# A change to a kernel

A Trainium2 kernel in raw Bass. Each change is traced through the code before it is run; then its result is given, and at the end why.

## The inputs

From the reference program:

~~~python
kernel_name = 'mk_vit_tower_cls_d1_tok_img512_r4_8c1fb7'
~~~

The reference program's inputs, by name, type and shape:

~~~text
x: float32 [32, 1, 128, 128]
cls_tok: float32 [1, 1, 128]
L0_tok_W1_w: float32 [128, 256]
L0_tok_W1_b: float32 [128]
L0_tok_W1_sw: float32 [128, 256]
L0_tok_W1_sb: float32 [128]
L0_tok_W2_w: float32 [128, 256]
L0_tok_W2_b: float32 [128]
L0_tok_W2_sw: float32 [128, 256]
L0_tok_W2_sb: float32 [128]
L0_tok_W3_w: float32 [128, 128]
L0_tok_W3_b: float32 [128]
L0_tok_eps_in1: float32 [256]
L0_tok_eps_out1: float32 [128]
L0_tok_eps_in2: float32 [256]
L0_tok_eps_out2: float32 [128]
L0_attn_Wq: float32 [128, 128]
L0_attn_bq: float32 [128]
L0_attn_Wk: float32 [128, 128]
L0_attn_bk: float32 [128]
L0_attn_Wv: float32 [128, 128]
L0_attn_bv: float32 [128]
L0_attn_Wo: float32 [128, 128]
L0_attn_bo: float32 [128]
L0_attn_rel_k: float32 [137, 16]
L0_attn_rel_v: float32 [137, 16]
L0_ffn_Wr: float32 [8, 128]
L0_ffn_br: float32 [8]
L0_ffn_W1: float32 [8, 128, 256]
L0_ffn_b1: float32 [8, 256]
L0_ffn_W2: float32 [8, 256, 128]
L0_ffn_b2: float32 [8, 128]
~~~

## The kernel

This version passes the check below. Parts that the changes do not touch are left out, as marked.

~~~python
from contextlib import ExitStack
import numpy as np
import concourse.bass as bass
from concourse import mybir
ALU = mybir.AluOpType
ACT = mybir.ActivationFunctionType
AX_X = mybir.AxisListType.X
F32 = mybir.dt.float32
F32R = mybir.dt.float32r
P = 128
IMG = 32
NPATCH = 64
PAIRS = IMG // 2
TOK = IMG * NPATCH
C = 128
PIX = 256
H, HD = 8, 16
PJ = H // 2
QC = NPATCH + 1
E = 8
FH = 256
BLK = 512
NBLK = TOK // BLK
TPB = BLK // P
MAX_REL = 68
SCALE = 1.0 / float(np.sqrt(C))
EPS = 1e-5
ALL = TOK + IMG
NT = PAIRS + 1
FB = ALL // 5
K_ID, K_PE, K_E8, K_VM, K_E8T = 0, 128, 256, 384, 512
K_PM, K_HP, K_KP, K_PR, K_PRIO = 640, 644, 646, 648, 664
K_ALL = 672
V_B1, V_SB1, V_EO1, V_B2, V_SB2, V_EO2, V_BQ, V_BK, V_BV, V_FB1 = 0, 1, 2, 3, 4, 5, 6, 7, 8, 9
NVEC = V_FB1 + E * FH // P
# ... lines 36 to 42 stand in the diff
    c = np.arange(P)[None, :]
    k = np.zeros((P, K_ALL), np.float32)
    k[:, K_ID:K_ID + P] = p == c
    pos = np.arange(NPATCH, dtype=np.float32)[:, None]
    div = np.exp(np.arange(0, C, 2, dtype=np.float32) * np.float32(-np.log(10000.0) / C))
    ang = pos * div
    pe = np.stack([np.sin(ang), np.cos(ang)], axis=-1).reshape(NPATCH, C)
    k[:, K_PE:K_PE + C] = np.concatenate([pe, pe], axis=0)
    k[:, K_E8:K_E8 + P] = p // HD == c % H
    k[:, K_VM:K_VM + P] = p % 2 == (c // HD) % 2
    k[:, K_E8T:K_E8T + P] = p % H == c // HD
    k[:, K_PM:K_PM + PJ] = p // 32 == np.arange(PJ)
    k[:, K_HP:K_HP + 2] = (p // HD) % 2 == np.arange(2)
    k[:, K_KP:K_KP + 2] = p % 2 == np.arange(2)
    k[:, K_PR:K_PR + PAIRS] = p // H == np.arange(PAIRS)
    k[:, K_PRIO:K_PRIO + E] = E - np.arange(E)[None, :]
    return k
def vit_kernel(nc, consts, x, cls_tok, W1_w, W1_b, W1_sw, W1_sb, W2_w, W2_b, W2_sw, W2_sb, W3_w, W3_b,
               eps_in1, eps_out1, eps_in2, eps_out2, Wq, bq, Wk, bk, Wv, bv, Wo, bo, rel_k, rel_v,
               Wr, br, fW1, fb1, fW2, fb2, out):
    with ExitStack() as ctx:
# ... lines 64 to 67 left out
        bank = [ctx.enter_context(nc.psum_tensor(f"bank{i}", [P, 512], F32)) for i in range(8)]
        kc = sb("kc", K_ALL)
        ident = kc[:, K_ID:K_ID + P]
        region_c = sb("region_c", PJ * IMG * QC)
        PT = region_c[:, :].rearrange("p (j b q) -> p j b q", j=PJ, b=IMG)
# ... lines 73 to 76 left out
        QP = region_d[:, 0:PJ * TOK].rearrange("p (j b q) -> p j b q", j=PJ, b=IMG)
        QPf = region_d[:, 0:PJ * TOK].rearrange("p (j t) -> p j t", j=PJ)
        HB = region_d[:, :].rearrange("p (u s t) -> p u s t", u=2, s=2)
        pc_rep = region_d[:, 0:TOK].rearrange("p (r h d) -> p r h d", r=PAIRS, h=H)
# ... lines 81 to 85 left out
        rvd = region_d[:, 3072:3072 + QC * HD].rearrange("p (q d) -> p q d", q=QC)
# ... lines 87 to 96 left out
        OT = xnT
        OTc = sb("OTc", IMG)
        vbd = sb("vbd", IMG * C)
        VBD = vbd[:, :].rearrange("p (b c) -> p b c", b=IMG)
        RVBD = sb("RVBD", QC * 32)
        RV = RVBD[:, :].rearrange("p (q s d) -> p q s d", q=QC, s=2)
# ... lines 103 to 135 left out
        clsv = sb("clsv", 8)
        kcq = sb("kcq", NPATCH)
        vcq = sb("vcq", NPATCH)
        Sc = sb("Sc", PAIRS * H)
        Sct = sb("Sct", PAIRS * H)
        cx = sb("cx", 2 * QC)
        p0d = sb("p0d", 4 * NPATCH)
        sml = sb("sml", 16)
        p0x = sb("p0x", IMG)
        ptt = sb("ptt", NPATCH)
# ... lines 146 to 149 left out
        nSc = sb("nSc", PAIRS * H)
        PcA = sb("PcA", PAIRS * H)
# ... lines 152 to 160 left out
        A2 = region_a[:, :].rearrange("p (j b q) -> p j b q", j=PJ, b=IMG)
# ... lines 162 to 170 left out
        names = """d_const d_rows d_bias d_w1 d_w2 d_x0 d_x1 d_x2 d_small d_rel d_rvd d_attn d_ffn d_fw1 d_out w1hi_ok w1_split xlo_ok xhi_ok
        vec_ps vecs_ok eo_act ei_act feo_ok wn_ok wnT_ps wnT_okA wnT_ok cls_n misc_ps misc_ok nb_ok
        d_cls d_w3 xperm_ok xT_ps xT_evA xT_evD g_ps gate_ok tmin_ok tanh_ok m_ok in_ps xi_ok y_ps h0_ok ve_ok rstd_ok
        xn_ok xnT_ps xnT_ok xnTd_ok q_ps k_ps v_ps QT_ok KT_ok QP_ok KM_ok VBD_ok cls_ps clsv_ok
        a2_ps a2_evA a2_evD kcq_ok tc_ok ua_ok uc_ok tcT_ps tc_red c0_ps cx_ok cexp_ok p0d_ok p0T_ps ptc_ok
        pc_m ve_c rstd_c
        s1_ps st_ok s_ps top_ok e_ok r_ok pn_ok pc_ok pt_ps pt_ok w1_ps w1_ev
# ... lines 178 to 181 left out
        S = {n: sem(n) for n in names}
# ... lines 183 to 193 left out
        def _(sp_):
# ... lines 195 to 204 left out
            for i, w in enumerate((Wq, Wk, Wv, Wo)):
                sp_.dma_start(wqkvo[:, i * C:(i + 1) * C], w).then_inc(S["d_attn"], 16)
            for par in range(2):
                src = bass.AP(tensor=rel_v.tensor, offset=rel_v.offset + 5 * HD, ap=[[HD, NPATCH], [1, QC * HD]])
                sp_.dma_start(region_d[par:P:2, 3072:3072 + QC * HD], src).then_inc(S["d_rvd"], 16)
            sp_.wait_ge(S["st_ok"], PAIRS)
# ... lines 211 to 214 left out
            for g in range(5):
                sp_.wait_ge(S["acc_ok"], 5 + 5 * (E - 1) + g + 1)
                if g < 4:
                    for b2 in range(2):
                        sp_.dma_start(ov[b2, 1:QC, 4 * g:4 * g + 4, :],
                                      acc[64 * b2:64 * b2 + 64, 4 * g:4 * g + 4, :]).then_inc(S["d_out"], 16)
                else:
                    sp_.dma_start(out[:, 0, :], acc[0:IMG, PAIRS, :]).then_inc(S["d_out"], 16)
            sp_.wait_ge(S["d_out"], 16 * 9)
        @block.gpsimd
        def _(pool):
# ... lines 226 to 247 left out
            bb = [P, BLK // NPATCH, NPATCH]
# ... lines 249 to 252 left out
            def deviation(n):
                pool.wait_ge(S["ve_ok"], n + 1)
                g.tensor_tensor(rstd[:, n * TPB:(n + 1) * TPB], ve[:, n * TPB:(n + 1) * TPB], mhalf[:, :],
                                ALU.pow).then_inc(S["rstd_ok"], 1)
            def queries(n):
                b = slice(n * BLK, (n + 1) * BLK)
                pool.wait_ge(S["QT_ok"], n + 1)
                g.tensor_tensor(QPf[:, 0, b], QT[:, b], kc[:, K_PM:K_PM + 1].to_broadcast([P, BLK]), ALU.mult)\
                    .then_inc(S["QP0_ok"], 1)
                if n == 0:
                    pool.wait_ge(S["kcq_ok"], 1)
                g.tensor_tensor(tc_[:, b].rearrange("p (b q) -> p b q", q=NPATCH),
                                QT[:, b].rearrange("p (b q) -> p b q", q=NPATCH),
# ... lines 266 to 273 stand in the diff
            deviation(3)
            for n in range(NBLK):
                queries(n)
            for n in range(NBLK):
                b = slice(n * BLK, (n + 1) * BLK)
                pool.wait_ge(S["KM_ok"], n + 1)
                kt = KT[:, b].rearrange("p (b q) -> p b q", q=NPATCH)
                g.tensor_tensor(kt, kt, relkT[:, 65:129].unsqueeze(1).to_broadcast(bb), ALU.add)\
                    .then_inc(S["ua_ok"], 1)
            pool.wait_ge(S["d_small"], 64)
            for n in range(NBLK):
                hv = h0[:, n * BLK:(n + 1) * BLK].rearrange("p (t c) -> p t c", c=C)
                ins = g.tensor_tensor(hv, hv, bob[:, :].unsqueeze(1).to_broadcast([P, TPB, C]), ALU.add)
            ins.then_inc(S["h0o_ok"], 1)
            for p in range(PAIRS):
                pool.wait_ge(S["r_ok"], p + 1)
                e_, r_ = SP[p % 4], rsum[:, 8 * (p % 2):8 * (p % 2) + 8]
                ev = e_[:, 0:512].rearrange("p (j k s) -> p j k s", j=PJ, s=2)
                rv = r_.rearrange("p (j s) -> p j s", j=PJ).unsqueeze(2).to_broadcast([P, PJ, NPATCH, 2])
# ... lines 293 to 296 left out
            def low(n):
                b = slice(n * BLK, n * BLK + (BLK if n < NBLK else IMG))
# ... lines 299 to 301 left out
            for n in range(5):
                m = P if n < NBLK else IMG
                w = TPB if n < NBLK else 1
# ... lines 305 to 312 left out
        def _(act):
            a = nc.scalar
            link = chain(act, "act_c")
            a.dma_start(kc[:, :], consts).then_inc(S["d_const"], 16)
# ... lines 317 to 319 left out
            def evac_xT(t):
# ... lines 321 to 323 left out
                a.activation(dst, bank[t % 2][:, :].rearrange("p (j m) -> p m j", j=4), ACT.Copy)\
                    .then_inc(S["xT_evA"], 1)
            def softplus(n):
# ... lines 327 to 330 left out
                a.activation(gate[:, b], bank[4 + n % 2][:, :], ACT.Identity, bias=nb[:, 0:1])\
                    .then_inc(S["gate_ok"], 1)
# ... lines 333 to 350 left out
            a.activation(wnT[:, 0:256], bank[3][:, 0:256], ACT.Copy).then_inc(S["wnT_okA"], 1)
# ... lines 352 to 359 left out
            a.activation(misc[:, :], bank[2][:, 128:128 + M_ALL], ACT.Copy).then_inc(S["misc_ok"], 1)
# ... lines 361 to 366 left out
            def evac_xn(n):
                b = slice(n * BLK, (n + 1) * BLK)
                act.wait_ge(S["xnT_ps"], n + 1)
                a.activation(xnT[:, b], bank[2 + n % 2][:, :], ACT.Copy).then_inc(S["xnT_ok"], 1)
                a.activation(xnTd[:, b, :], bank[2 + n % 2][:, :].unsqueeze(2).to_broadcast([P, BLK, 2]),
                             ACT.Copy).then_inc(S["xnTd_ok"], 1)
            def evac_qk(n):
                b = slice(n * BLK, (n + 1) * BLK)
                act.wait_ge(S["q_ps"], n + 1)
                a.activation(QT[:, b], bank[6][:, :], ACT.Identity, bias=vecs[:, V_BQ:V_BQ + 1])\
                    .then_inc(S["QT_ok"], 1)
# ... lines 378 to 383 stand in the diff
                    for s in range(2):
                        last = a.activation(
                            VBD[:, 4 * u:4 * u + 4, :].rearrange("p b (j s d) -> p (b j) s d", s=2, d=HD)[:, :, s],
# ... lines 387 to 400 stand in the diff
                a.activation(A2[:, :, :, 8 * i:8 * i + 4].rearrange("p j b q -> p (j b) q"),
                             bank[(2 * i) % 4][:, :].rearrange("p (q m) -> p m q", q=4), ACT.Copy)\
                    .then_inc(S["a2_evA"], 1)
                if i % 2 == 1:
                    n = i // 2
# ... lines 406 to 413 stand in the diff
                    p = i - 1
                    act.wait_ge(S["top_ok"], p + 1)
                    if p >= 4:
                        act.wait_ge(S["pt_ps"], p - 3)
                        act.wait_ge(S["pc_ok"], p - 3)
                    if p >= 2:
                        act.wait_ge(S["r_ok"], p - 1)
                    o = 8 * (p % 2)
                    a.activation(SP[p % 4][:, 512:520], SP[p % 4][:, 512:520], ACT.Exp)
                    src = bank[2 + p % 2][:, :].rearrange("p (j k s) -> p j s k", j=PJ, s=2)
                    dst = SP[p % 4][:, 0:512].rearrange("p (j k s) -> p j s k", j=PJ, s=2)
                    for h in range(H):
# ... lines 426 to 439 stand in the diff
                act.wait_ge(S["x2T_ps"], n + 1)
                a.activation(x_hi[:, n * BLK:n * BLK + m], bank[7][:, 0:m], ACT.Copy).then_inc(S["xhi_ok"], 1)
                a.activation(xn2T[:, n * BLK:n * BLK + m], bank[7][:, 0:m], ACT.Copy).then_inc(S["x2T_ok"], 1)
            def gelu(i):
                e, s, blk = i // 10, i % 2, (i // 2) % 5
                act.wait_ge(S["h_ps"], i + 1)
                if e >= 2 and i % 10 == 0:
                    act.wait_ge(S["y2_ps"], 5 * (e - 1))
                v = V_FB1 + 2 * e + s
                a.activation(HB[:, e % 2, s, blk * FB:(blk + 1) * FB], bank[i % 4][:, 0:FB], ACT.Gelu,
                             bias=vecs[:, v:v + 1]).then_inc(S["gelu_ok"], 1)
# ... lines 451 to 460 left out
            for n in range(5):
                m = BLK if n < NBLK else IMG
                act.wait_ge(S["cT_ps"], n + 1)
                a.activation(combT[0:E, n * BLK:n * BLK + m], bank[4 + n % 4][0:E, 0:m], ACT.Copy)\
# ... lines 465 to 468 left out
        def _(dve):
# ... lines 470 to 489 left out
            def clamp(n):
                b = slice(n * BLK, (n + 1) * BLK)
                dve.wait_ge(S["g_ps"], n + 1)
                v.tensor_scalar(sp[:, b], bank[4 + n % 2][:, :], nb[:, 0:1], 30.0, ALU.add, ALU.min).then_inc(S["tmin_ok"], 1)
# ... lines 494 to 521 left out
            dve.wait_ge(S["rstd_c"], 1)
            link(v.tensor_copy(sml[0:1, 0:1], clsn[0:1, 2:3]))
            v.tensor_scalar(clsn[0:1, :], clsr[0:1, :], mv[0:1, 0:1], sml[0:1, 0:1], ALU.subtract, ALU.mult)\
                .then_inc(S["cls_n"], 1)
            clamp(0)
            evac_xT(5)
            clamp(1)
            evac_xT(7)
            dve.wait_ge(S["d_rvd"], 32)
            for s in range(2):
                v.tensor_scalar(RV[:, :, s, :], rvd, kc[:, K_KP + s:K_KP + s + 1], None, ALU.mult)
                if s == 0:
# ... lines 534 to 540 stand in the diff
                dve.wait_ge(S["m_ok"], n + 1)
                v.scalar_tensor_tensor(xi[:, b], bank[IN_BANKS[n]][:, :], nb[:, 1:2], gate[:, b], op0=ALU.add,
                                       op1=ALU.mult).then_inc(S["xi_ok"], 1)
            def embed(n):
                b = slice(n * BLK, (n + 1) * BLK)
                dve.wait_ge(S["y_ps"], n + 1)
                v.tensor_tensor(h0[:, b].rearrange("p (t c) -> p t c", c=C),
                                bank[Y_BANKS[n]][:, :].rearrange("p (t c) -> p t c", c=C),
                                posb[:, :].unsqueeze(1).to_broadcast([P, TPB, C]), ALU.add)\
                    .then_inc(S["h0_ok"], 1)
                dve.wait_ge(S["h0_ok"], n + 1)
                moments(h0, n, TPB, P, "ve_ok")
# ... lines 553 to 571 left out
            def masked_queries(n):
                b = slice(n * BLK, (n + 1) * BLK)
                dve.wait_ge(S["QT_ok"], n + 1)
                for j in range(1, PJ):
                    last = v.tensor_scalar(QPf[:, j, b], QT[:, b], kc[:, K_PM + j:K_PM + j + 1], None, ALU.mult)
                last.then_inc(S["QP_ok"], 1)
            def masked_keys(n):
                b = slice(n * BLK, (n + 1) * BLK)
                dve.wait_ge(S["KT_ok"], n + 1)
                for s in range(2):
                    last = v.tensor_scalar(KM[:, b, s], KT[:, b], kc[:, K_HP + s:K_HP + s + 1], None, ALU.mult)
                last.then_inc(S["KM_ok"], 1)
# ... lines 584 to 591 stand in the diff
                    .then_inc(S["relkb_ok"], 1)
            dve.wait_ge(S["cls_ps"], 1)
            link(v.tensor_tensor(clsv[:, 0:2], bank[2][:, CLS:CLS + 2], vecs[:, V_BQ:V_BK + 1], ALU.add))
            link(v.tensor_copy(clsv[:, 2:3], bank[2][:, CLS + 2:CLS + 3]))
            link(v.tensor_tensor(clsv[:, 3:4], clsv[:, 1:2], relkT[:, 64:65], ALU.add))
            link(v.tensor_tensor(clsv[:, 4:5], clsv[:, 3:4], clsv[:, 0:1], ALU.mult))
            v.tensor_tensor(clsv[:, 5:6], clsv[:, 2:3], relvT[:, 64:65], ALU.add).then_inc(S["clsv_ok"], 1)
# ... lines 599 to 615 stand in the diff
                dve.wait_ge(S["tcT_ps"], g + 1)
                dst = (Sc if g < 4 else Sct)[:, (g % 4) * 32:(g % 4) * 32 + 32]
                v.tensor_reduce(dst, bank[4 + g % 4][:, :].rearrange("p (m d) -> p m d", d=HD), axis=AX_X,
                                op=ALU.add).then_inc(S["tc_red"], 1)
            for i in range(8):
                if i < 4:
                    masked_keys(i)
                dve.wait_ge(S["a2_ps"], 2 * i + 2)
                v.tensor_copy(A2[:, :, :, 8 * i + 4:8 * i + 8].rearrange("p j b q -> p (j b) q"),
                              bank[(2 * i + 1) % 4][:, :].rearrange("p (q m) -> p m q", q=4))\
# ... lines 626 to 633 stand in the diff
                if p >= 2:
                    dve.wait_ge(S["s_ps"], p - 1)
                v.tensor_tensor(ST[p % 2].rearrange("p (j m) -> p j m", j=PJ),
                                bank[p % 2][:, :].rearrange("p (j m) -> p j m", j=PJ),
                                A2[:, :, 2 * p:2 * p + 2, :].rearrange("p j b q -> p j (b q)"), ALU.add)\
                    .then_inc(S["st_ok"], 1)
            def softmax(p, r, new):
                if r is not None:
                    q = slice(8 * (r % 2), 8 * (r % 2) + 8)
                    dve.wait_ge(S["e_ok"], r + 1)
                    total = mark(v.tensor_tensor(esum[:, q], esum[:, q], SP[r % 4][:, 512:520], ALU.add))
                if p is not None:
                    o = slice(8 * (p % 2), 8 * (p % 2) + 8)
                    dve.wait_ge(S["s_ps"], p + 1)
                    most = mark(v.tensor_reduce(top[:, o].rearrange("p (j s) -> p j s", j=PJ),
                                                bank[2 + p % 2][:, :].rearrange("p (j k s) -> p j s k", j=PJ, s=2),
# ... lines 650 to 662 left out
                    add(new)
                if p is not None:
                    after(most)
                    if p >= 4:
                        dve.wait_ge(S["pc_ok"], p - 3)
                    v.tensor_tensor(SP[p % 4][:, 512:520], ntop[:, o], nSc[:, p * H:(p + 1) * H], ALU.subtract)\
                        .then_inc(S["top_ok"], 1)
            def probs(p):
                dve.wait_ge(S["pt_ps"], p + 1)
                v.tensor_copy(PT[:, :, 2 * p:2 * p + 2, 0:NPATCH],
                              bank[4 + p % 2][:, :].rearrange("p (j b q) -> p j b q", j=PJ, b=2)).then_inc(S["pt_ok"], 1)
            cv = cx[:, :].rearrange("p (b k) -> p b k", b=2)
# ... lines 675 to 682 stand in the diff
                v.tensor_scalar(cv[:, :, NPATCH], m2, -1.0, c00, ALU.mult, ALU.add).then_inc(S["cx_ok"], 1)
            def class_probs():
                dve.wait_ge(S["cexp_ok"], 1)
                link(v.tensor_reduce(r2, cv, axis=AX_X, op=ALU.add))
                link(v.reciprocal(sml[:, 8:10], r2))
                v.tensor_tensor(p0d[:, :].rearrange("p (b k s) -> p b k s", b=2, s=2),
                                cv[:, :, 0:NPATCH].unsqueeze(3).to_broadcast([P, 2, NPATCH, 2]),
                                sml[:, 8:10].unsqueeze(2).unsqueeze(3).to_broadcast([P, 2, NPATCH, 2]), ALU.mult)
                link(v.tensor_tensor(sml[:, 10:12], cv[:, :, NPATCH], sml[:, 8:10], ALU.mult))
                v.tensor_tensor(p0x[:, :].rearrange("p (r b) -> p r b", b=2),
                                kc[:, K_PR:K_PR + PAIRS].unsqueeze(2).to_broadcast([P, PAIRS, 2]),
                                sml[:, 10:12].unsqueeze(1).to_broadcast([P, PAIRS, 2]), ALU.mult)\
                    .then_inc(S["p0d_ok"], 1)
# ... lines 696 to 702 stand in the diff
                                                  pv[:, :, :, 0], kc[:, K_KP:K_KP + 1], tv, op0=ALU.mult,
                                                  op1=ALU.add)
                    if b2 == 0:
# ... lines 706 to 722 stand in the diff
                                     PcA[:, 32 * n:32 * n + 32].unsqueeze(2).to_broadcast([P, 32, HD]))
                last.then_inc(S["rep_ok"], 1)
            dve.wait_ge(S["w1_ev"], 8)
            for n in range(NBLK):
                b = slice(n * BLK, (n + 1) * BLK)
                dve.wait_ge(S["pcT_ps"], n + 1)
                if n:
                    dve.wait_ge(S["pc_m"], n)
                v.tensor_tensor(tmpx[:, :].rearrange("p (b q) -> p b q", q=NPATCH),
                                bank[5 + n % 3][:, :].rearrange("p (b q) -> p b q", q=NPATCH),
                                vcq[:, :].unsqueeze(1).to_broadcast([P, 8, NPATCH]), ALU.mult)\
                    .then_inc(S["pcx_ok"], 1)
                dve.wait_ge(S["pcx_ok"], n + 1)
                v.tensor_tensor(OT[:, b], OT[:, b], tmpx[:, :], ALU.add).then_inc(S["pc_m"], 1)
            dve.wait_ge(S["d_fw1"], 16)
            v.tensor_copy(w1_hi[:, :], w1_sb[:, :]).then_inc(S["w1hi_ok"], 1)
            dve.wait_ge(S["pc_m"], NBLK)
            ov = OT[:, :].rearrange("p (b q) -> p b q", q=NPATCH)
# ... lines 741 to 746 left out
            link(v.scalar_tensor_tensor(OTc[:, :], bank[4][:, 0:IMG], vecs[:, V_BV:V_BV + 1], OTc[:, :],
                                        op0=ALU.add, op1=ALU.add))
            v.scalar_tensor_tensor(OTc[:, :], bank[4][:, IMG:2 * IMG], clsv[:, 5:6], OTc[:, :], op0=ALU.mult,
# ... lines 750 to 752 left out
            link(v.memset(lg[:, PAIRS * E:NT * E], 0.0))
            def residual(n):
                if n < NBLK:
# ... lines 756 to 763 left out
            def norm2(n):
                full = n < NBLK
# ... lines 766 to 779 left out
            prio = kc[:, K_PRIO:K_PRIO + E].unsqueeze(1).to_broadcast(full)
# ... lines 781 to 784 left out
            v.tensor_tensor(lv[:, 0:PAIRS, :], lp[:, 0:PAIRS, :],
                            brb[:, :].unsqueeze(1).to_broadcast([P, PAIRS, E]), ALU.add)
            link(v.tensor_tensor(lv[0:IMG, PAIRS, :], lp[0:IMG, PAIRS, :], brb[0:IMG, :], ALU.add))
# ... lines 788 to 806 left out
            for g in range(5):
                dve.wait_ge(S["base_ps"], g + 1)
                if g < NBLK:
# ... lines 810 to 815 left out
            for e in range(E):
                for g in range(5):
# ... lines 818 to 820 left out
                    for i in range(4 if g < 4 else 1):
                        t = 4 * g + i
                        m = P if t < PAIRS else IMG
# ... lines 824 to 828 left out
        def _(pe):
            t_ = nc.tensor
            def mm(o, l, r, start=True, stop=True):
                return t_.matmul(o, l, r, start=start, stop=stop)
            def patches(t):
# ... lines 834 to 837 left out
                for j in range(4):
                    src = (2 * s + r) * 1024 + (4 * jh + j) * P
                    last = t_.transpose(bank[t % 2][:, j * P:(j + 1) * P], xperm[:, src:src + P], ident)
                last.then_inc(S["xT_ps"], 1)
            def embed1(w, n):
                b = slice(n * BLK, (n + 1) * BLK)
                if n >= 2 and w == 0:
                    pe.wait_ge(S["gate_ok"], n - 1)
                    pe.wait_ge(S["tmin_ok"], n - 1)
                if w == 0 and n % 2 == 0:
                    pe.wait_ge(S["xT_evA"], n + 2)
                    pe.wait_ge(S["xT_evD"], n + 2)
                o = bank[4 + n % 2] if w == 0 else bank[IN_BANKS[n]]
                mm(o[:, :], WnT[:, w, 0, :], xT[:, 0, b], True, False)
                mm(o[:, :], WnT[:, w, 1, :], xT[:, 1, b], False, True)\
                    .then_inc(S["g_ps" if w == 0 else "in_ps"], 1)
            def keep_warm(times):
                for _ in range(times):
                    mm(bank[7][:, 0:P], ident, ident)
# ... lines 857 to 862 left out
            t_.transpose(bank[2][:, 0:NVEC], rows[0:NVEC, :], ident[0:NVEC, 0:NVEC]).then_inc(S["vec_ps"], 1)
# ... lines 864 to 866 left out
            for w in range(2):
# ... lines 868 to 870 left out
                for r in range(2):
                    last = t_.transpose(bank[3][:, (2 * w + r) * P:(2 * w + r + 1) * P],
                                        wn[:, w, r * P:(r + 1) * P], ident)
                last.then_inc(S["wnT_ps"], 1)
            keep_warm(1)
            embed1(0, 0)
            patches(4)
            patches(5)
            embed1(0, 1)
            patches(6)
            patches(7)
            pe.wait_ge(S["d_w3"], 16)
            pe.wait_ge(S["d_rel"], 64)
            pe.wait_ge(S["cls_n"], 1)
            o = bank[2][:, 128:128 + M_ALL]
            t_.transpose(o[:, M_W3:M_W3 + C], w3[:, :], ident)
            t_.transpose(o[:, M_WR:M_WR + E], wr[0:E, :], ident[0:E, 0:E])
            t_.transpose(o[:, M_RK:M_RK + P], rel_rows[:, 0:C], ident)
            t_.transpose(o[:, M_RK + P:M_RK + P + 1], rel_rows[0:1, C:2 * C], ident[0:1, 0:1])
            t_.transpose(o[:, M_RV:M_RV + 65], rel_rows[0:65, 2 * C:3 * C], ident[0:65, 0:65])
            t_.transpose(o[:, M_XC:M_XC + 1], clsn[0:1, :], ident[0:1, 0:1]).then_inc(S["misc_ps"], 1)
# ... lines 892 to 906 stand in the diff
                last.then_inc(S["y_ps"], 1)
            def turn1(n):
                pe.wait_ge(S["xn_ok"], n + 1)
                if n == 0:
                    pe.wait_ge(S["clsv_ok"], 1)
                if n == 1:
                    pe.wait_ge(S["h0_ok"], 1)
                if n >= 2:
                    pe.wait_ge(S["xnTd_ok"], n - 1)
# ... lines 916 to 935 stand in the diff
                    for i in range(4):
                        im = 8 * n + 4 * half + i
# ... lines 938 to 960 stand in the diff
                pe.wait_ge(S["tc_ok" if g < 4 else "uc_ok"], n + 1)
                if g >= 4:
                    pe.wait_ge(S["tc_red"], g - 3)
                for i in range(TPB):
                    t = n * TPB + i
                    last = t_.transpose(bank[4 + n][:, i * P:(i + 1) * P], src[:, t * P:(t + 1) * P], ident)
                last.then_inc(S["tcT_ps"], 1)
            pe.wait_ge(S["QP_ok"], 4)
            pe.wait_ge(S["QP0_ok"], 4)
            pe.wait_ge(S["VBD_ok"], 8)
            pe.wait_ge(S["relkb_ok"], 2)
            for a in range(16):
                if a >= 4:
                    pe.wait_ge(S["a2_evA" if a % 2 == 0 else "a2_evD"], (a - 4) // 2 + 1)
                elif a >= 2:
                    pe.wait_ge(S["xnTd_ok"], 4)
                for i in range(4):
                    q = 4 * a + i
                    last = mm(bank[a % 4][:, i * P:(i + 1) * P], relk_bd[:, 2 * (64 - q):2 * (64 - q) + P],
                              QP[:, :, :, q])
                last.then_inc(S["a2_ps"], 1)
                if a == 7:
                    pe.wait_ge(S["h0_ok"], 4)
# ... lines 984 to 991 stand in the diff
                    pe.wait_ge(S["a2_evD"], 8)
                    pe.wait_ge(S["KM_ok"], 4)
                else:
                    pe.wait_ge(S["st_ok"], p - 1)
                o = bank[p % 2][:, :].rearrange("p (j b q) -> p j b q", j=PJ, b=2)
                for b2 in range(2):
                    im = 2 * p + b2
                    last = mm(o[:, :, b2, :], KM[:, im * NPATCH:(im + 1) * NPATCH, :].rearrange("p t s -> p (t s)"),
                              QP[:, :, im, :])
                last.then_inc(S["s1_ps"], 1)
            def turn_scores(p):
                pe.wait_ge(S["st_ok"], p + 1)
                if p >= 2:
                    pe.wait_ge(S["top_ok"], p - 1)
                    pe.wait_ge(S["e_ok"], p - 1)
                for j in range(PJ):
                    last = t_.transpose(bank[2 + p % 2][:, j * P:(j + 1) * P], ST[p % 2][:, j * P:(j + 1) * P], ident)
                last.then_inc(S["s_ps"], 1)
            def turn_probs(p):
# ... lines 1011 to 1020 stand in the diff
            def values(p):
                u = p // 2
                pe.wait_ge(S["pt_ok"], p + 1)
                if p == 0:
                    pe.wait_ge(S["ptc_ok"], 1)
                if u >= 2:
                    pe.wait_ge(S["w1_ev"], u - 1)
                for b2 in range(2):
                    im = 2 * p + b2
                    c0 = (im % 4) * QC
                    for j in range(PJ):
                        last = mm(bank[6 + u % 2][32 * j:32 * j + 32, c0:c0 + QC], VBD[:, im, 32 * j:32 * j + 32],
                                  PT[:, j, im, :])
# ... lines 1034 to 1056 stand in the diff
                    pe.wait_ge(S["pt_ok"], PAIRS)
                if n in (1, 2):
                    pe.wait_ge(S["w1_ev"], 8)
                if n == 3:
                    pe.wait_ge(S["pcx_ok"], 1)
                for i in range(TPB):
                    last = t_.transpose(bank[5 + n % 3][:, i * P:(i + 1) * P],
                                        pc_rep[:, n * TPB + i, :, :].rearrange("p h d -> p (h d)"), ident)
                last.then_inc(S["pcT_ps"], 1)
            for n in range(4):
                if n == 2:
                    pe.wait_ge(S["e_ok"], PAIRS)
                for i in range(16):
                    q = 16 * n + i
                    for j in range(PJ):
                        last = mm(bank[n][32 * j:32 * j + 32, i * IMG:(i + 1) * IMG],
# ... lines 1073 to 1076 left out
            mm(bank[4][:, IMG:2 * IMG], kc[:, K_E8T:K_E8T + P], p0x[:, :])
            for j in range(PJ):
                last = mm(bank[4][32 * j:32 * j + 32, 0:IMG], RVBD[:, 32 * NPATCH:32 * NPATCH + 32], PT[:, j, :, NPATCH])
# ... lines 1080 to 1082 left out
            for n in range(NBLK):
                if n >= 2:
                    pe.wait_ge(S["h1_ok"], n - 1)
                for i in range(TPB):
                    t = n * TPB + i
                    last = mm(bank[5 + n % 2][:, i * C:(i + 1) * C], OT[:, t * P:(t + 1) * P], wo)
                last.then_inc(S["op_ps"], 1)
                if n == 1:
                    mm(bank[4][0:IMG, 128:256], OTc[:, :], wo).then_inc(S["opc_ps"], 1)
            def turn2(n):
# ... lines 1093 to 1095 left out
                for i in range(TPB if n < 4 else 1):
                    m = P if n < 4 else IMG
                    last = t_.transpose(bank[7][:, i * P:i * P + m], ST[n % 2][0:m, i * C:(i + 1) * C], ident[0:m, 0:m])
                last.then_inc(S["x2T_ps"], 1)
            def up(e, blk):
                for s in range(2):
# ... lines 1102 to 1107 left out
                    mm(o, w1_hi[:, w], x_hi[:, t], True, False)
                    mm(o, w1_lo[:, w], x_hi[:, t], False, False)
                    mm(o, w1_hi[:, w], x_lo[:, t], False, True).then_inc(S["h_ps"], 1)
            def router(n):
# ... lines 1112 to 1114 left out
                for t in range(4 * n, 4 * n + TPB if n < NBLK else NT):
                    m = P if t < PAIRS else IMG
                    last = mm(bank[4][0:m, 256 + t * E:256 + (t + 1) * E], xn2T[:, t * P:t * P + m], WrT)
# ... lines 1118 to 1132 left out
            def down(e):
                for g in range(5):
# ... lines 1135 to 1138 left out
                    for i in range(4 if g < 4 else 1):
                        t = 4 * g + i
                        m = P if t < PAIRS else IMG
                        for s in range(2):
                            last = mm(bank[4 + (10 + u) % 4][0:m, i * C:(i + 1) * C], HB[:, e % 2, s, t * P:t * P + m],
# ... lines 1144 to 1149 left out
            for g in range(5):
                if g == 4:
                    pe.wait_ge(S["cT_ok"], 1)
                for i in range(4 if g < 4 else 1):
                    t = 4 * g + i
                    m = P if t < PAIRS else IMG
                    last = t_.transpose(bank[4 + g % 4][0:E, i * P:i * P + m], comb[0:m, t * E:(t + 1) * E],
                                        ident[0:m, 0:m])
                last.then_inc(S["cT_ps"], 1)
            pe.wait_ge(S["d_small"], 64)
            for g in range(5):
# ... lines 1161 to 1165 left out
                for i in range(4 if g < 4 else 1):
                    t = 4 * g + i
                    m = P if t < PAIRS else IMG
                    last = mm(bank[4 + u % 4][0:m, i * C:(i + 1) * C], combT[0:E, t * P:t * P + m], b2s[0:E, :])
# ... lines 1170 to 1175 left out
_NAMES = ['x', 'cls_tok'] + ['L0_tok_' + n for n in (
    'W1_w', 'W1_b', 'W1_sw', 'W1_sb', 'W2_w', 'W2_b', 'W2_sw', 'W2_sb', 'W3_w', 'W3_b', 'eps_in1', 'eps_out1',
    'eps_in2', 'eps_out2')] + ['L0_attn_' + n for n in (
        'Wq', 'bq', 'Wk', 'bk', 'Wv', 'bv', 'Wo', 'bo', 'rel_k', 'rel_v')] + ['L0_ffn_' + n for n in (
            'Wr', 'br', 'W1', 'b1', 'W2', 'b2')]
def kernel(**inputs):
# ... lines 1182 to 1191 left out
    args.append(nc.dram_tensor("out_0", (IMG, QC, C), _mybir.dt.float32, kind="ExternalOutput").ap())
# ... lines 1193 to 1195 left out
~~~

## The check

Each version is built for the chip and then run in the instruction-level simulator with its race detector on. The run must end, and the outputs must be finite and agree with the reference within bounds. A version can fail by a data race, a semaphore race, a deadlock, NaN or inf, wrong values, a read of memory that it has not written, or a refusal by the build. The simulator fills memory that was never written with NaN and refuses most reads of bytes that still belong to an earlier tile.

## Change 1, to the kernel above

~~~diff
--- before.py
+++ after.py
@@ -36,7 +36,7 @@
 M_W3, M_WR, M_RK, M_RV, M_XC = 0, 128, 136, 265, 330
 M_ALL = 331
 IN_BANKS = (6, 7, 0, 1)
-Y_BANKS = (3, 6, 4, 5)
+Y_BANKS = (3, 5, 4, 5)
 CLS = 128 + M_ALL
 def constants():
     p = np.arange(P)[:, None]
@@ -266,8 +266,8 @@
                                 kcq[:, :].unsqueeze(1).to_broadcast(bb), ALU.mult).then_inc(S["tc_ok"], 1)
             gated(0)
             gated(1)
+            deviation(0)
             gated(2)
-            deviation(0)
             gated(3)
             deviation(1)
             deviation(2)
@@ -378,6 +378,7 @@
                 act.wait_ge(S["k_ps"], n + 1)
                 a.activation(KT[:, b], bank[7][:, :], ACT.Identity, bias=vecs[:, V_BK:V_BK + 1])\
                     .then_inc(S["KT_ok"], 1)
+            def evac_v(n):
                 for half in range(2):
                     u = 2 * n + half
                     act.wait_ge(S["v_ps"], u + 1)
@@ -387,14 +388,12 @@
                             bank[half][:, :].rearrange("p (m s d) -> p m s d", s=2, d=HD)[:, :, s],
                             ACT.Copy, scale=kc[:, K_KP + s:K_KP + s + 1])
                     last.then_inc(S["VBD_ok"], 1)
-            evac_xn(0)
-            evac_xn(1)
-            evac_qk(0)
-            evac_xn(2)
-            evac_qk(1)
-            evac_xn(3)
-            evac_qk(2)
-            evac_qk(3)
+            for n in range(NBLK):
+                evac_xn(n)
+                if n:
+                    evac_v(n - 1)
+                evac_qk(n)
+            evac_v(3)
             act.wait_ge(S["clsv_ok"], 1)
             for i in range(8):
                 act.wait_ge(S["a2_ps"], 2 * i + 1)
@@ -406,8 +405,8 @@
                     b = slice(n * BLK, (n + 1) * BLK)
                     act.wait_ge(S["ua_ok"], n + 1)
                     a.activation(KT[:, b], KT[:, b], ACT.Copy, scale=clsv[:, 0:1]).then_inc(S["uc_ok"], 1)
-            for i in range(PAIRS + 5):
-                if i == 1:
+            for i in range(1, PAIRS + 1):
+                if i == 4:
                     act.wait_ge(S["cx_ok"], 1)
                     a.activation(cx[:, :], cx[:, :], ACT.Exp, scale=SCALE).then_inc(S["cexp_ok"], 1)
                 if 1 <= i <= PAIRS:
@@ -426,14 +425,6 @@
                         last = a.activation(dst[:, h // 2, h % 2], src[:, h // 2, h % 2], ACT.Exp, scale=SCALE,
                                             bias=ntop[:, o + h:o + h + 1], accum_out=esum[:, o + h:o + h + 1])
                     last.then_inc(S["e_ok"], 1)
-                p = i - 5
-                if 0 <= p < PAIRS and p % 2 == 1:
-                    u = p // 2
-                    act.wait_ge(S["w1_ps"], u + 1)
-                    o = bank[6 + u % 2][:, 0:4 * QC].rearrange("p (b q) -> p b q", b=4)
-                    a.activation(OT[:, 256 * u:256 * u + 256].rearrange("p (b q) -> p b q", b=4),
-                                 o[:, :, 0:NPATCH], ACT.Copy)
-                    a.activation(OTc[:, 4 * u:4 * u + 4], o[:, :, NPATCH], ACT.Copy).then_inc(S["w1_ev"], 1)
             a.preload_act_table_set("gelu_and_others")
             def evac_x2(n):
                 m = BLK if n < NBLK else IMG
@@ -534,7 +525,6 @@
                     clamp(2)
             dve.wait_ge(S["d_small"], 64)
             link(v.tensor_tensor(posb[:, :], posb[:, :], kc[:, K_PE:K_PE + C], ALU.add))
-            clamp(3)
             def inner(n):
                 b = slice(n * BLK, (n + 1) * BLK)
                 dve.wait_ge(S["in_ps"], n + 1)
@@ -584,8 +574,7 @@
             def norm1(n):
                 normalise(h0, n, TPB, P, "rstd_ok", "xn_ok", "xnT_ps", n - 1)
             inner(0)
-            inner(1)
-            embed(0)
+            clamp(3)
             dve.wait_ge(S["misc_ok"], 1)
             for s in range(2):
                 v.tensor_scalar(RKB[:, :, s], relkT, kc[:, K_HP + s:K_HP + s + 1], None, ALU.mult)\
@@ -599,17 +588,19 @@
             v.tensor_scalar(kcq[:, :], misc[:, M_RK + 63:M_RK - 1:-1], clsv[:, 1:2], None, ALU.add)\
                 .then_inc(S["kcq_ok"], 1)
             v.tensor_scalar(vcq[:, :], misc[:, M_RV + 63:M_RV - 1:-1], clsv[:, 2:3], None, ALU.add)
-            embed(1)
+            embed(0)
+            inner(1)
             norm1(0)
             inner(2)
+            embed(1)
             inner(3)
             norm1(1)
             embed(2)
+            masked_queries(0)
             norm1(2)
-            masked_queries(0)
             embed(3)
+            masked_queries(1)
             norm1(3)
-            masked_queries(1)
             masked_queries(2)
             masked_queries(3)
             def red(g):
@@ -626,8 +617,7 @@
                     .then_inc(S["a2_evD"], 1)
                 if i >= 4:
                     red(i - 4)
-            for g in range(4, 8):
-                red(g)
+            dve.wait_ge(S["tc_red"], 4)
             link(v.tensor_scalar(nSc[:, :], Sc[:, :], -SCALE, None, ALU.mult))
             def add(p):
                 dve.wait_ge(S["s1_ps"], p + 1)
@@ -675,8 +665,8 @@
             m2, c00, r2 = sml[:, 2:4], sml[:, 4:5], sml[:, 6:8]
             def class_scores():
                 dve.wait_ge(S["c0_ps"], 1)
-                cps = bank[4][:, 0:P].rearrange("p (b k) -> p b k", b=2)
-                v.tensor_copy(c00, bank[4][:, P:P + 1])
+                cps = bank[7][:, 0:P].rearrange("p (b k) -> p b k", b=2)
+                v.tensor_copy(c00, bank[7][:, P:P + 1])
                 link(v.tensor_reduce(m2, cps, axis=AX_X, op=ALU.max))
                 link(v.tensor_scalar(m2, m2, c00, None, ALU.max))
                 v.tensor_tensor(cv[:, :, 0:NPATCH], cps, m2.unsqueeze(2).to_broadcast([P, 2, NPATCH]), ALU.subtract)
@@ -696,7 +686,7 @@
             def class_turned():
                 dve.wait_ge(S["p0T_ps"], 1)
                 for b2 in range(2):
-                    pv = bank[5][:, b2 * P:(b2 + 1) * P].rearrange("p (r j s) -> p r j s", r=PAIRS, j=PJ)
+                    pv = bank[6][:, b2 * P:(b2 + 1) * P].rearrange("p (r j s) -> p r j s", r=PAIRS, j=PJ)
                     tv = ptt[:, :].rearrange("p (r j) -> p r j", j=PJ)
                     link(v.tensor_scalar(tv, pv[:, :, :, 1], kc[:, K_KP + 1:K_KP + 2], None, ALU.mult))
                     last = v.scalar_tensor_tensor(PT[:, :, b2:IMG:2, NPATCH].rearrange("p j r -> p r j"),
@@ -706,17 +696,27 @@
                         link(last)
                 last.then_inc(S["ptc_ok"], 1)
             add(0)
-            for p in range(PAIRS + 3):
+            def outputs(u):
+                dve.wait_ge(S["w1_ps"], u + 1)
+                o = bank[6 + u % 2][:, 0:4 * QC].rearrange("p (b q) -> p b q", b=4)
+                v.tensor_copy(OT[:, 256 * u:256 * u + 256].rearrange("p (b q) -> p b q", b=4), o[:, :, 0:NPATCH])
+                v.tensor_copy(OTc[:, 4 * u:4 * u + 4], o[:, :, NPATCH]).then_inc(S["w1_ev"], 1)
+            for p in range(PAIRS + 6):
                 softmax(p if p < PAIRS else None, p - 2 if 0 <= p - 2 < PAIRS else None,
                         p + 1 if p + 1 < PAIRS else None)
-                if p == 0:
+                if 3 <= p < PAIRS + 3:
+                    probs(p - 3)
+                if p < 2:
+                    red(4 + 2 * p)
+                    red(5 + 2 * p)
+                if p == 2:
                     class_scores()
-                if p == 1:
+                if p == 3:
                     class_probs()
-                if p == 2:
+                if p == 4:
                     class_turned()
-                if p >= 3:
-                    probs(p - 3)
+                if p >= 6 and p % 2 == 1:
+                    outputs((p - 7) // 2)
             dve.wait_ge(S["pc_ok"], PAIRS)
             for n in range(NBLK):
                 last = v.tensor_copy(pc_rep[:, 4 * n:4 * n + 4, :, :].rearrange("p r h d -> p (r h) d"),
@@ -892,15 +892,13 @@
             embed1(0, 2)
             pe.wait_ge(S["wnT_ok"], 1)
             embed1(1, 0)
-            embed1(1, 1)
             embed1(0, 3)
-            embed1(1, 2)
             def embed3(n):
                 pe.wait_ge(S["xi_ok"], n + 1)
-                if n == 0:
-                    pe.wait_ge(S["misc_ok"], 1)
-                if n >= 2:
-                    pe.wait_ge(S["gate_ok"], n + 1)
+                if n:
+                    pe.wait_ge(S["gate_ok"], (4, 3, 4)[n - 1])
+                if n == 3:
+                    pe.wait_ge(S["h0_ok"], 2)
                 for i in range(TPB):
                     t = n * TPB + i
                     last = mm(bank[Y_BANKS[n]][:, i * C:(i + 1) * C], xi[:, t * P:(t + 1) * P], W3T)
@@ -916,20 +914,19 @@
                 for i in range(TPB):
                     last = t_.transpose(bank[2 + n % 2][:, i * P:(i + 1) * P], ST[n % 2][:, i * C:(i + 1) * C], ident)
                 last.then_inc(S["xnT_ps"], 1)
-            def qkv(n):
+            def queries_keys(n):
                 b = slice(n * BLK, (n + 1) * BLK)
                 pe.wait_ge(S["xnT_ok"], n + 1)
-                if n == 0:
-                    pe.wait_ge(S["d_attn"], 64)
-                    pe.wait_ge(S["xi_ok"], 4)
-                    pe.wait_ge(S["h0_ok"], 2)
-                else:
+                if n:
                     pe.wait_ge(S["QT_ok"], n)
                 mm(bank[6][:, :], wq, xnT[:, b]).then_inc(S["q_ps"], 1)
                 if n:
                     pe.wait_ge(S["KT_ok"], n)
                 mm(bank[7][:, :], wk, xnT[:, b]).then_inc(S["k_ps"], 1)
+            def values_of(n):
                 pe.wait_ge(S["xnTd_ok"], n + 1)
+                if n == 0:
+                    pe.wait_ge(S["xi_ok"], 4)
                 for half in range(2):
                     if n:
                         pe.wait_ge(S["VBD_ok"], 2 * n - 1 + half)
@@ -938,23 +935,30 @@
                         last = mm(bank[half][:, i * C:(i + 1) * C],
                                   xnTd[:, im * NPATCH:(im + 1) * NPATCH, :].rearrange("p t s -> p (t s)"), wv)
                     last.then_inc(S["v_ps"], 1)
-            embed3(0)
+            pe.wait_ge(S["misc_ok"], 1)
             pe.wait_ge(S["d_attn"], 64)
             mm(bank[2][:, CLS:CLS + 1], wq, xcT)
             mm(bank[2][:, CLS + 1:CLS + 2], wk, xcT)
             mm(bank[2][:, CLS + 2:CLS + 3], wv, xcT).then_inc(S["cls_ps"], 1)
-            embed1(1, 3)
+            embed3(0)
+            embed1(1, 1)
+            embed1(1, 2)
             embed3(1)
             turn1(0)
+            embed1(1, 3)
             embed3(2)
+            queries_keys(0)
             turn1(1)
-            qkv(0)
+            values_of(0)
             embed3(3)
+            queries_keys(1)
             turn1(2)
-            qkv(1)
+            values_of(1)
+            queries_keys(2)
             turn1(3)
-            qkv(2)
-            qkv(3)
+            values_of(2)
+            queries_keys(3)
+            values_of(3)
             def turn_cls(g):
                 n = g % 4
                 src = tc_ if g < 4 else KT
@@ -984,8 +988,6 @@
                     pe.wait_ge(S["KT_ok"], 4)
                 if a >= 8 and a % 2 == 1:
                     turn_cls((a - 8) // 2)
-            for g in range(4, 8):
-                turn_cls(g)
             def scores(p):
                 if p < 2:
                     pe.wait_ge(S["a2_evA"], 8)
@@ -1011,10 +1013,8 @@
                 pe.wait_ge(S["pn_ok"], p + 1)
                 if p >= 2:
                     pe.wait_ge(S["pt_ok"], p - 1)
-                elif p == 0:
-                    pe.wait_ge(S["cx_ok"], 1)
                 else:
-                    pe.wait_ge(S["ptc_ok"], 1)
+                    pe.wait_ge(S["tc_red"], 5 + p)
                 for j in range(PJ):
                     last = t_.transpose(bank[4 + p % 2][:, j * P:(j + 1) * P], SP[p % 4][:, j * P:(j + 1) * P], ident)
                 last.then_inc(S["pt_ps"], 1)
@@ -1034,23 +1034,27 @@
                 if p % 2 == 1:
                     last.then_inc(S["w1_ps"], 1)
             scores(0)
-            pe.wait_ge(S["tc_red"], 8)
-            t_.transpose(bank[4][:, 0:P], Sct[:, :], ident)
-            mm(bank[4][:, P:P + 1], kc[:, K_E8:K_E8 + P], clsv[:, 4:5]).then_inc(S["c0_ps"], 1)
-            for p in range(PAIRS + 4):
+            for p in range(PAIRS + 5):
                 if p < PAIRS:
                     turn_scores(p)
                 if p + 1 < PAIRS:
                     scores(p + 1)
+                if p < 2:
+                    turn_cls(4 + 2 * p)
+                    turn_cls(5 + 2 * p)
                 if p == 2:
+                    pe.wait_ge(S["tc_red"], 8)
+                    t_.transpose(bank[7][:, 0:P], Sct[:, :], ident)
+                    mm(bank[7][:, P:P + 1], kc[:, K_E8:K_E8 + P], clsv[:, 4:5]).then_inc(S["c0_ps"], 1)
+                if p == 4:
                     pe.wait_ge(S["p0d_ok"], 1)
                     for b2 in range(2):
-                        last = t_.transpose(bank[5][:, b2 * P:(b2 + 1) * P], p0d[:, b2 * P:(b2 + 1) * P], ident)
+                        last = t_.transpose(bank[6][:, b2 * P:(b2 + 1) * P], p0d[:, b2 * P:(b2 + 1) * P], ident)
                     last.then_inc(S["p0T_ps"], 1)
                 if 0 <= p - 3 < PAIRS:
                     turn_probs(p - 3)
-                if p >= 4:
-                    values(p - 4)
+                if p >= 5:
+                    values(p - 5)
             def turn_pc(n):
                 pe.wait_ge(S["rep_ok"], n + 1)
                 if n == 0:
~~~

### Trace

1. The diff, in order.
- `Y_BANKS` (3,6,4,5) becomes (3,5,4,5).
- Pool: `deviation(0)` moves before `gated(2)`.
- ACT: `evac_qk` is split, adding `evac_v`, in a new order. The class Exp moves to i == 4. The `w1_ps` evacuation leaves ACT.
- DVE: `clamp(3)` moves after `inner(0)`; inner/embed/norm1/masked_queries are reordered. `red(4..7)` moves into the softmax loop, with `wait_ge(tc_red, 4)`. Class scores move to bank 7 and class_turned to bank 6. `outputs(u)` now writes OT, OTc and `w1_ev`.
- PE: embed1/embed3 are reordered with new waits. qkv is split into `queries_keys` and `values_of`. turn_cls(4..7), the c0 block and the p0T block move; values lags by 5.

2. Start of PE: embed1(0,2), embed1(1,0), embed1(0,3). embed1(0,3) reuses bank 5 and waits `gate_ok` >= 2, `tmin_ok` >= 2, both from n=1. embed1(0,2) has the n % 2 == 0 wait `xT_evA` >= 4. `clamp(2)` (bank 4) runs in the s == 0 branch. clamp(3) comes after inner(0), which needs `in_ps` 1 and `m_ok` 1. `m_ok` comes from Pool's gated(0), whose body is not printed; if gated(n) needs only the softplus output n, it closes. embed1(1,0) precedes embed1(0,3) on PE, so inner(0) needs nothing of clamp(3). ACT's bank 5 read for n=3 follows g_ps 4, ahead of PE's misc wait. Whether the ACT block places its misc copy before or after softplus(3) does not create a cycle with PE, since g_ps 4 comes earlier on PE. An ACT wait on `tmin_ok` 4 would need inner(0), hence m_ok 1, from Pool gated(0), which rests on softplus(0), earlier on ACT.

3. Could gated(n) need tmin or tanh for all n? DVE used to run clamp(3) before inner(0). If ACT batches tanh after all four softplus inputs (Gelu/Exp sets), and that batch waits on `tmin_ok` 4, inner(0) would block on m_ok. Those lines are left out. The printed `embed1` waits gate_ok and tmin_ok separately per n, and ACT's `gate` write is per n, so nothing printed shows this batch.

4. embed3 waits. n=0: xi_ok 1, bank 3. Bank 3 held wnT; ACT's wnT copy precedes its misc copy, so misc_ok 1 covers the ACT half and wnT_ok is waited too. n=1: bank 5, gate_ok 4, xi_ok 2. gate_ok 4 says ACT has read bank 5; DVE's clamp(3) read precedes inner(1) on the in-order DVE, so xi_ok 2 covers it. n=2: bank 4, gate_ok 3, and xi_ok 3 covers clamp(2). n=3: bank 5 again, gate_ok 4, `h0_ok` 2 is embed(1)'s read. That closes the changed bank.

5. DVE against PE order. PE: cls matmuls (bank 2), embed3(0), embed1(1,1) to bank 7, (1,2) to bank 0, embed3(1), turn1(0), embed1(1,3) to bank 1, embed3(2), queries_keys(0), turn1(1), values_of(0), embed3(3), queries_keys(1), turn1(2), and so on. DVE: inner(0), clamp(3), class vectors, embed(0), inner(1), norm1(0), inner(2), embed(1), inner(3), norm1(1), embed(2), masked_queries(0), norm1(2), embed(3), masked_queries(1), norm1(3).
- embed3(1) needs inner(1), before norm1(0). Fine.
- norm1(0) needs rstd_ok 1. Pool's deviation(0) follows gated(1) and precedes gated(2). It needs ve_ok 1 from embed(0). Pool gated(2) then feeds inner(2), after norm1(0). No cycle.
- embed1(1,3) needs no xn. embed3(2) needs inner(2), after norm1(0). embed(1) needs embed3(1). inner(3) needs m_ok 4 and in_ps 4. gated(3) precedes deviation(1). norm1(1) needs rstd_ok 2 from embed(1). Fine.
- embed(2) needs embed3(2), before queries_keys(0). masked_queries(0) needs QT_ok 1: ACT runs evac_xn(0), evac_qk(0), with queries_keys(0) before turn1(1). Fine; turn1(1) needs xn_ok 2, already done.
- norm1(2) needs xnT_ps n-1 = 1 and rstd_ok 3. Pool deviation(2) needs ve_ok 3, from embed(2). Fine. embed(3) needs embed3(3), after values_of(0). values_of(0) needs xnTd_ok 1 and xi_ok 4. Fine. masked_queries(1) needs QT_ok 2. ACT after evac_qk(0): evac_xn(1), evac_v(0), evac_qk(1). queries_keys(1) needs xnT_ok 2, QT_ok 1, KT_ok 1; turn1(1) and values_of(0) precede it. Fine. norm1(3) needs xnT_ps 2 and deviation(3).

6. Bank 6 and 7 for queries_keys(0). Bank 6 was embed1(1,0), read by inner(0), covered by embed3(0)'s xi wait. Bank 7 was embed1(1,1), read by inner(1); embed3(1) waited xi_ok 2. keep_warm's bank 7 writes are PE's own. values_of(0): banks 0 and 1 read by inner(2), inner(3): xi_ok 4. Values 2n-1+half for n=1 gives 1 and 2. Fine. The old `h0_ok` 2 guarded bank 6 as Y bank and is unneeded now. xnT/OT aliasing to older tensors is in unprinted declarations; xnT_ok waits are unchanged. turn1 into bank 2 at n=0 waits clsv_ok 1; bank 3 at n=1 waits h0_ok 1. turn1(2) waits xnTd_ok 1, turn1(3) waits 2. ACT and PE stay acyclic: values_of(1) needs turn1(1)'s evacuation and evac_v(0); ACT evac_xn(2) follows evac_qk(1) and needs turn1(2), before values_of(1). evac_v(1) follows. Good.

7. A2 loop: a=0,1 use banks 0 and 1. VBD_ok 8 covers evac_v(3). a=2,3 wait xnTd_ok 4. turn_cls(0..3) use banks 4..7 after a=9,11,13,15. Bank 4 and bank 5 Y reads are covered by h0_ok 4 at a=7; banks 6,7 by `KT_ok` 4.

8. turn_cls(4..7) use banks 4..7. turn_cls(4) waits uc_ok 1, tc_red 1; tc_red 4 is reached by DVE red(0..3) in its own loop. PE at p=0: turn_scores(0), scores(1), turn_cls(4), (5). scores(1) waits a2_evA 8, a2_evD 8 and KM_ok 4. DVE: add(0), softmax(0, add(1)), red(4), red(5), softmax(1, add(2)), red(6), (7). scores(2) at p=1 waits st_ok 1. PE p=1: turn_scores(1), scores(2), turn_cls(6),(7). Fine. nSc reads only Sc (g<4); the self-wait tc_red 4 covers it. KT is modified in place by uc: scores read KM, not KT. uc_ok 4 is reached inside ACT's i loop.

9. PE p=2: turn_scores(2) waits top_ok 1, e_ok 1. ACT at i=1 processes p=0. scores(3), then tc_red 8, bank 7. turn_cls(7) used bank 7 and red(7) is the eighth. DVE order at p=2: softmax(2), class_scores waits c0_ps. It follows red(7). ACT i=4 waits cx_ok before batch p=3: needs DVE p=2 done, which needs e_ok 1 for r=0 (ACT i=1). Fine. DVE p=3: softmax(3, r=1, add 4), probs(0), class_probs waits cexp_ok.
- probs(0) needs pt_ps 1, PE p=3: turn_probs(0) waits pn_ok 1 (r=0's division, DVE p=2 with Pool) and tc_red 5 (bank 4). turn_probs(1) waits tc_red 6 (bank 5). Closed.
- PE p=3 turn_scores(3) waits top_ok 2, e_ok 2, ACT i=2. Fine. PE p=4: turn_scores(4) waits e_ok 3, top_ok 3; scores(5) waits st_ok 4; p0d_ok from DVE p=3. DVE p=3 needs cexp_ok from ACT i=4, which precedes top_ok 4. Fine.
- DVE p=4: softmax(4) waits s_ps 5 (turn_scores(4), before p0d wait), pc_ok 1 from Pool, PE-independent; the lookahead add(5) needs scores(5), before it. probs(1) needs turn_probs(1), which sits on PE after the p0T block at p=4: p0d_ok done at DVE p=3. Fine. class_turned then waits p0T_ps.

10. Bank 6 for p0T: previous reader red(6), covered by tc_red 8 at p=2. Next writer of bank 6: values(0) at p=5, waits `ptc_ok` 1, after DVE's class_turned reads. Bank 7: values(2), u=1, at p=7; class_scores read it before ptc_ok. Closed. ptt and PT class column writes are followed by ptc_ok.

11. values(p-5): PE loop 21 trips, last values(15) at p=20. outputs(u) at DVE p=7,9,...,21: u=0..7; range(22) ends at 21. u=0 at p=7 needs w1_ps 1: values(1) at PE p=6. PE p=6 waits pt_ok 2, turn_probs(3) waits pt_ok 2. DVE p=7's softmax precedes it, waiting s_ps 8 (PE p=7), so PE p=7: turn_scores(7) waits top_ok 6; turn_probs(4) waits pn_ok 5 (r=4, DVE p=6) and pt_ok 3. Fine. values for u=2 (p=4, PE 9) waits w1_ev 1, done at DVE 7. values(14), u=7, waits w1_ev 6: outputs(5) at DVE 17, PE 19. Outputs(5) needs values(11), PE 16. Fine. DVE probs range p-3 up to 15 at p=18.
- ACT range(1,17) covers p=0..15; i=4 included. pt_ps p-3 for p=4 needs turn_probs(0), PE p=3; turn_scores(4) precedes nothing it needs. The turn_scores(6) wait e_ok 5 needs it. Closed.

12. Readers of OT and OTc: DVE now writes them. `wait_ge(w1_ev, 8)` precedes the tmpx add on DVE, and OTc write is ordered with the first copy only by queue; w1_ev increments on the second copy. OT's copy lacks an increment of its own, but w1_ev 8 is from a later op on a FIFO queue. OT aliases xnT, whose last readers are queries_keys(3): q_ps/k_ps precede ACT's KT_ok, which DVE's masked_keys waits at 4. A same-engine pair for OTc is guarded by w1_ev 8.

13. cx_ok dropped from turn_probs(0): bank 4 no longer holds class scores. ptc_ok dropped from turn_probs(1): bank 5 likewise. The pc_rep turns in bank 5, 6, 7 still wait w1_ev 8 for n 1 and 2. Region_d's QP readers end with scores(15), unchanged. The gelu table preload after the loop gains no PSUM access. evac_x2's bank 7 is far later.

14. Forecast: no printed place fails. The riskiest new access is values(0) writing bank 6 after class_turned read it, closed by `wait_ge(S["ptc_ok"], 1)`. What remains is unprinted: gated, softplus and the tanh lines around the moved clamp(3). The version is forecast to pass.

Verdict before the run: it passes the check (chance of passing: 77 in 100).

### Result

The version passed the check.

## Why change 1 passed

A near version failed with a data race:

~~~text
RaceCondition: Single-core race (core 0)
READ(Sc) without proper synchronization with prior op WRITE(Sc) which is DVE instruction #128, but this READ is only synchronized with DVE instructions through #127.
Prior Instruction I-970 : DVE TensorReduce wait:S[tcT_ps]>=2 out=[dt.float32@Sc_set+32:[[128, 128], [1, 32]]] in=[dt.float32@bank5_set:[[512, 128], [16, 32], [1, 16]]] op=AluOpType.add axis=AxisListType.X  update:S[tc_red]++1
[cut]
~~~

From that version to this one:

~~~diff
--- before.py
+++ after.py
@@ -618,4 +618,5 @@
                 if i >= 4:
                     red(i - 4)
+            dve.wait_ge(S["tc_red"], 4)
             link(v.tensor_scalar(nSc[:, :], Sc[:, :], -SCALE, None, ALU.mult))
             def add(p):
~~~

The change could most easily have broken at `link(v.tensor_scalar(nSc[:, :], Sc[:, :], -SCALE, ...))`. It reads all of `Sc`, which `red(0)` to `red(3)` write on the same DVE queue.

The passing kernel ran `red(4)` to `red(7)` in between. `turn_cls(g)` waits `tc_red` >= g - 3, and the matching `red(g)` waits `tcT_ps` >= g + 1, so those waits carried the completion of `red(0)` to `red(3)` back to DVE through PE. The change moves these calls into the softmax loop, after the read, and that protection leaves with them.

`dve.wait_ge(S["tc_red"], 4)` replaces it. The near version lacks only this line. Its message names a TensorReduce from bank5 into `Sc` at +32 that waits `tcT_ps` >= 2, which is `red(1)`, #128.

"Through #127" fits a recount. PE at a = 15 waits `a2_evD` >= 6, and DVE at i = 7 waits `a2_ps` >= 16, which proves the copy of i = 5, likely #127, just before `red(1)`.

The rule comes from the message: DVE queue order alone does not order a read after a write. The Vector engine page agrees that same-engine read-after-write needs a wait, though it reports one intervening DVE op removed the stale read in its measurements. Effect on a chip: not run.

The trace in hindsight. Step 8 decided it: "nSc reads only Sc (g<4); the self-wait tc_red 4 covers it". It closed the right place, though without saying that the moved `red(4..7)` had carried the order before. Steps 2 and 3 rested on unprinted lines for `gated`, `softplus` and the tanh; step 5 likewise for `normalise`. The pass settles, in the simulator, that the moved `clamp(3)` makes no cycle or race. It also settles there the bank 6 handover in step 10 and the OT and OTc evacuation by DVE in step 12. The final doubt about unprinted lines in step 14 is closed by the same run.

To carry over. When work is moved out from between a DVE write and a later DVE read of the same buffer, check whether its cross-engine waits were what proved the write complete, and look for an explicit wait on the writer's semaphore in their place.
